# A change to a kernel

A Trainium2 kernel in Tile. Each change is traced through the code before it is run; then its result is given, and at the end why.

## The inputs

From the reference program:

~~~python
kernel_name = 'mk_gps_d1_gnn_r8_d510b8'
~~~

The reference program's inputs, by name, type and shape:

~~~text
x: float32 [2500, 512]
src: int32 [42500]
dst: int32 [42500]
edge_type_8: int32 [42500]
L0_gnn_W_self: float32 [512, 512]
L0_gnn_b_self: float32 [512]
L0_gnn_W_rel: float32 [16, 512, 512]
L0_gnn_b_rel: float32 [16, 512]
L0_mix_qkv_w: float32 [1536, 512]
L0_mix_qkv_b: float32 [1536]
L0_mix_out_w: float32 [512, 512]
L0_mix_out_b: float32 [512]
L0_mix_ln_gamma: float32 [512]
L0_mix_ln_beta: float32 [512]
L0_ffn_Ins_tk: float32 [1, 16, 512]
L0_ffn_gate_w: float32 [512, 8]
L0_ffn_expert_w: float32 [8, 512, 512]
L0_ffn_expert_b: float32 [8, 512]
L0_ffn_gamma_w: float32 [8, 512]
L0_ffn_beta_w: float32 [8, 512, 512]
L0_ffn_rmod_w: float32 [512, 8]
~~~

## The kernel

This version passes the check below. Parts that the changes do not touch are left out, as marked.

~~~python
from contextlib import ExitStack, nullcontext
import concourse.bass as bass
import concourse.tile as tile
from concourse import mybir
from concourse.masks import make_identity, make_upper_triangular
from concourse._compat import with_exitstack
F32 = mybir.dt.float32
F32R = mybir.dt.float32r
F16 = mybir.dt.float16
I32 = mybir.dt.int32
AF = mybir.ActivationFunctionType
ALU = mybir.AluOpType
AX = mybir.AxisListType
ENG = mybir.EngineType
PSUM = bass.MemoryType.PSUM
DRAM = bass.MemoryType.DRAM
P = 128
N = 2500
D = 512
DC = D // P
NT = (N + P - 1) // P
NP = NT * P
LAST = N - (NT - 1) * P
G = 4
NG = NT // G
E2 = 42500
EP, EC = 125, 340
R = 8
HEADS = 8
NEX = 8
NI = 16
B = 32
NB = (N + B - 1) // B
Q = 5
CAP = Q * P
BT = P // B
NCH = NB * Q
NCOL = 400
FAR = 1 << 20
OUTSIDE = 1 << 20
BATCHES = ((0, 12), (12, NT))
STEP = (2.9, 3.35)
UB = 5
AHEAD = 6
PLACE = (1.04, 5.2)
SPLITS = 1
SPLIT = 48
EPS_LN = 1e-5
EPS_NORM = 1e-8
@with_exitstack
def gps_layer(ctx: ExitStack, tc: tile.TileContext, a: dict, out: bass.AP):
    nc = tc.nc
    ctx.enter_context(tc.manual_schedule(engines={ENG.PE, ENG.DVE, ENG.Activation, ENG.SP}))
    const = ctx.enter_context(tc.tile_pool(name="const", bufs=1))
    dram = ctx.enter_context(tc.tile_pool(name="dram", bufs=1, space=DRAM))
    table = [dram.tile([R * N, D], F32, name=f"table{h}") for h in range(2)]
    ent = [dram.tile([P * NCOL, 2], I32, name="ent0"), dram.tile([E2 + CAP, 2], I32, name="ent1")]
    raw0 = dram.tile([E2, 2], I32, name="raw0")
    acc_d = dram.tile([NP, D], F32, name="acc_d")
    base_d = dram.tile([NP, D], F32, name="base_d")
    bias_d = dram.tile([NEX, D], F32, name="bias_d")
    ident = const.tile([P, P], F32, name="ident")
    make_identity(nc, ident)
    eps_ln = const.tile([P, 1], F32, name="eps_ln")
    nc.gpsimd.memset(eps_ln, EPS_LN)
    ones = const.tile([P, P], F32, name="ones")
    nc.gpsimd.memset(ones, 1.0)
    before = const.tile([P, P], F32, name="before")
    make_upper_triangular(nc, before, val=1.0, diag=False)
    iota = const.tile([P, P], F32, name="iota")
    lane_id = const.tile([P, 1], F32, name="lane_id")
    rev = const.tile([P, NEX], F32, name="rev")
    gate = const.tile([P, DC, NEX], F32, name="gate")
    lng = const.tile([P, DC], F32, name="lng")
    lnb = const.tile([P, DC], F32, name="lnb")
    gam_b = const.tile([P, NEX], F32, name="gam_b")
    rgam_b = const.tile([P, NEX], F32, name="rgam_b")
    mv_all = const.tile([P, NT, 2], F32, name="mv_all")
    rstd_all = const.tile([P, NT], F32, name="rstd_all")
    rstd1 = const.tile([P, NT], F32, name="rstd1")
    murstd = const.tile([P, NT], F32, name="murstd")
    iota_h = const.tile([P, B], F32, name="iota_h")
    flag = const.tile([1, 1], I32, name="flag")
    es_x = ExitStack()
    xn_pool = es_x.enter_context(tc.tile_pool(name="xnT", bufs=1, side="right"))
    lists = [(const, xn_pool)[h].tile([P, (NCOL, NCH)[h], 2], I32, name=f"list{h}")
             for h in range(2)]
    loc = [(const, xn_pool)[h].tile([P, NCH], F32, name=f"loc{h}") for h in range(2)]
    seg = ctx.enter_context(tc.tile_pool(name="seg", bufs=1))
    seg2 = ctx.enter_context(tc.tile_pool(name="seg2", bufs=2))
    seg_ps = ctx.enter_context(tc.tile_pool(name="seg_ps", bufs=2, space=PSUM))
    msgs = [seg.tile([P, 2, D], F32, name=f"msg{i}") for i in range(4)]
    def constants():
        nc.gpsimd.iota(lane_id, pattern=[[0, 1]], base=0, channel_multiplier=1,
                       allow_small_or_imprecise_dtypes=True)
        nc.gpsimd.iota(iota, pattern=[[1, P]], base=0, channel_multiplier=0,
                       allow_small_or_imprecise_dtypes=True)
        nc.gpsimd.iota(rev, pattern=[[-1, NEX]], base=NEX, channel_multiplier=0,
                       allow_small_or_imprecise_dtypes=True)
        for t in loc:
            nc.gpsimd.iota(t, pattern=[[B, NB], [0, Q]], base=0, channel_multiplier=0,
                           allow_small_or_imprecise_dtypes=True)
        for t in msgs:
            nc.gpsimd.memset(t, 0.0)
        nc.sync.dma_start(gate, a["gate"])
        nc.sync.dma_start(lng, a["ln_g"])
        nc.sync.dma_start(lnb, a["ln_b"])
    def rows_of(j):
        return P if j < NT - 1 else LAST
    def tile_of(v, j):
        return v[j * P:(j + 1) * P, :]
    def stats(pool, x, mv):
        st = pool.tile([P, 6], F32, name="st")
        nc.vector.bn_stats(st, x)
        nc.vector.bn_aggr(mv, st)
    def std(r, var):
        nc.scalar.activation(r, var, AF.Sqrt, bias=eps_ln)
    def load_x(t, j):
        if rows_of(j) < P:
            nc.gpsimd.memset(t, 0.0)
        nc.sync.dma_start(t[:rows_of(j), :], a["x"][j * P:j * P + rows_of(j), :])
    def high(hi, x):
        nc.scalar.copy(hi, x)
    def low(lo, x, hi):
        nc.vector.tensor_sub(lo, x, hi.bitcast(F32))
    def product(ps, lhs, rhs, stop=True):
        (lh, ll), (rh, rl) = lhs, rhs
        for c in range(DC):
            nc.tensor.matmul(ps, lh(c), rh(c), start=(c == 0), stop=False,
                             skip_group_check=not stop)
            nc.tensor.matmul(ps, lh(c), rl(c), start=False, stop=False, skip_group_check=not stop)
        for c in range(DC):
            nc.tensor.matmul(ps, ll(c), rh(c), start=False, stop=stop and c == DC - 1,
                             skip_group_check=not stop)
    def together(i, group, reason):
        tc.declare_no_dep(i.ins, group=group, reason=reason)
        tc.add_to_no_dep_group(group, i.ins)
    ends, beside = [], []
    now = {"half": None, "tails": False, "heads": False, "scan": True, "summed": 0, "based": 0,
           "placing": None, "ffn": False, "gather": None, "room": 0.0, "credit": 0.0}
    END = object()
    def tick(us, end=None):
        todo = ends[:]
        ends.clear()
        for f in todo:
            g = f()
            if callable(g):
                ends.append(g)
        if end is not None:
            ends.append(end)
        for it in beside[:]:
            if next(it, END) is END:
                beside.remove(it)
        if now["placing"] is not None:
            now["room"] += us / PLACE[now["half"] is not None]
            while now["room"] >= 1.0:
                now["room"] -= 1.0
                if next(now["placing"], END) is END:
                    now["placing"] = None
                    break
        if now["half"] is not None:
            now["credit"] += us
            while now["credit"] >= STEP[now["half"]]:
                now["credit"] -= STEP[now["half"]]
                next(summing, END)
    def drain():
        while beside or ends:
            tick(0.0)
    def wait(n):
        for _ in range(n):
            yield
    def sort_messages(sp, sp2, pp):
        src = xn_pool.tile([EP, EC], I32, name="src")
        dst = sp.tile([EP, EC], I32, name="dst")
        nxt = sp.tile([EP, EC], I32, name="nxt")
        rel = sp.tile([EP, EC], I32, name="rel")
        def grid(v):
            return v.rearrange("(p c) -> p c", c=EC)
        halves = sp.tile([P, NB + 1], F32, name="halves")
        nc.gpsimd.iota(halves, pattern=[[1, NB + 1]], base=0, channel_multiplier=0,
                       allow_small_or_imprecise_dtypes=True)
        nc.gpsimd.memset(nxt, FAR)
        nc.gpsimd.memset(lists[0][:, :, 0], OUTSIDE)
        nc.gpsimd.memset(lists[0][:, :, 1], FAR)
        nc.sync.dma_start(src, grid(a["src"]))
        nc.sync.dma_start(dst, grid(a["dst"]))
        nc.sync.dma_start(rel, grid(a["rel"]))
        body = E2 - EC
        nc.sync.dma_start(nxt[:EP - 1, :], grid(a["dst"][1:1 + body]))
        nc.sync.dma_start(nxt[EP - 1:EP, :EC - 1],
                          a["dst"][1 + body:].rearrange("(p c) -> p c", p=1))
        yield from wait(3)
        down = sp.tile([EP, EC], F32, name="down")
        t = down.bitcast(I32)
        buckets = []
        for h, to in enumerate((src, dst)):
            nc.vector.tensor_single_scalar(t, to, 5, op=ALU.arith_shift_right)
            b = sp.tile([EP, EC], F16, name=f"bucket{h}")
            nc.vector.tensor_copy(b, t)
            buckets.append(b)
            yield
        count = sp.tile([EP, 2 * NB + 2], F32, name="count")
        earlier = sp.tile([EP, NB + 1 - SPLIT], F32, name="earlier")
        nc.vector.tensor_single_scalar(halves, halves, 0.5, op=ALU.subtract)
        def signs(h, b, to):
            sign = sp.tile([EP, EC], F16, name="sign")
            nc.scalar.activation(sign, buckets[h], AF.Sign, bias=halves[:EP, b:b + 1],
                                 scale=-1.0, accum_out=to)
        rank = sp.tile([EP, EC], F16, name="rank")
        for b in range(SPLIT):
            nc.vector.tensor_scalar(rank, buckets[0], float(b), None, op0=ALU.is_equal,
                                    op1=ALU.add, accum_out=count[:, b:b + 1])
            if b % 3 == 2:
                for k in range(b // 3 * 2, min(b // 3 * 2 + 2, NB + 1 - SPLIT)):
                    signs(0, SPLIT + k, earlier[:, k:k + 1])
                yield
        nc.vector.tensor_sub(count[:, SPLIT:NB], earlier[:, 1:], earlier[:, :-1])
        nc.vector.tensor_single_scalar(count[:, SPLIT:NB], count[:, SPLIT:NB], 0.5, op=ALU.mult)
        yield
        sums = pp.tile([P, 512], F32, name="sums")
        tot, pre = sums[:, :2 * NB + 2], sums[:EP, 256:256 + NB]
        nc.tensor.matmul(pre, before[:EP, :EP], count[:, :NB], start=True, stop=True)
        yield
        base = sp.tile([EP, NB], F32, name="base")
        nc.vector.tensor_copy(base, pre)
        entries = []
        for h, (to, of) in enumerate(((src, dst), (dst, src))):
            e = (xn_pool, sp)[h].tile([EP, EC, 2], I32, name=f"entry{h}")
            nc.vector.scalar_tensor_tensor(e[:, :, 0], rel, float(N), of, op0=ALU.mult,
                                           op1=ALU.add)
            nc.vector.tensor_copy(e[:, :, 1], to)
            entries.append(e)
            yield
        nc.sync.dma_start(ent[0].rearrange("(p c) o -> p c o", p=P), lists[0])
        nc.sync.dma_start(ent[1][E2:, :].rearrange("(p c) o -> p c o", p=P),
                          lists[0][:, :Q, :])
        for h, to in enumerate((raw0[:, :], ent[1][:E2, :])):
            nc.sync.dma_start(to.rearrange("(p c) o -> p c o", p=EP), entries[h])
        nc.vector.tensor_tensor(down, dst, nxt, op=ALU.is_gt)
        nc.vector.tensor_reduce(count[:, 2 * NB + 1:], down, AX.X, ALU.add)
        done = []
        def windows():
            nc.tensor.matmul(tot, ones[:EP, :], count, start=True, stop=True)
            yield
            total = sp.tile([P, 2 * NB + 2], F32, name="total")
# ... lines 246 to 248 left out
            starts = sp.tile([1, NB + 1], I32, name="starts")
            nc.vector.tensor_copy(starts, s[0:1, :])
            worst = sp.tile([P, NB], F32, name="worst")
            nc.vector.tensor_sub(worst, s[:, 1:], s[:, :NB])
            nc.vector.tensor_tensor(worst, worst, total[:, :NB], op=ALU.max)
            bad = sp.tile([P, 1], F32, name="bad")
# ... lines 255 to 271 left out
            other = sp.tile([P, NCH], F32, name="other")
# ... lines 273 to 282 left out
        for cols, n in ((slice(0, half), 3), (slice(half, EC), 2)):
            rk = rank[:, cols]
            for b0 in range(0, NB, n):
                bs = range(b0, min(b0 + n, NB))
                hots, ats = [], []
                for b in bs:
                    hots.append(sp2.tile([EP, half], F16, name="hot", bufs=4))
                    nc.vector.tensor_single_scalar(hots[-1], buckets[0][:, cols], float(b),
                                                   op=ALU.is_equal)
                for b, hot in zip(bs, hots):
                    ats.append(sp2.tile([EP, half], F16, name="at", bufs=4))
# ... lines 294 to 324 left out
    def places(place, entry):
        for c in range(EC):
            with tc.issue_after(now["gather"].ins) if now["gather"] else nullcontext():
                i = nc.gpsimd.indirect_dma_start(
                    out=ent[0][:, :],
                    out_offset=bass.IndirectOffsetOnAxis(ap=place[:, c:c + 1], axis=0),
                    in_=entry[:, c, :], in_offset=None)
            together(i, "scatter", "each entry has a place of its own")
            yield
    def hot_of(h, t):
        nb = min(BT, NB - t * BT)
        hot = seg2.tile([P, BT * Q, B], F32, name="hot")
        wide = [P, nb * Q, B]
        at = loc[h][:, t * BT * Q:t * BT * Q + nb * Q]
        nc.vector.tensor_tensor(hot[:, :nb * Q], iota_h.unsqueeze(1).to_broadcast(wide),
                                at.unsqueeze(2).to_broadcast(wide), op=ALU.is_equal)
        return hot
# ... lines 342 to 355 left out
    def sums(h, begin, done):
        hot, took = hot_of(h, 0), gather(h, 0, 0)
        yield
        for t in range(NT):
            nb = min(BT, NB - t * BT)
            ps = seg_ps.tile([P, D], F32, name="sum")
# ... lines 362 to 378 left out
    def own_product(t, ps):
        s = slice(t * P, (t + 1) * P)
        product(ps, (lambda c: xh[:, c, s], lambda c: xl[:, c, s]),
                (lambda c: own["h"][:, c, :], lambda c: own["l"][:, c, :]), stop=False)
        return True
    def store_first(t, ps, rows, more):
        s = seg2.tile([P, D], F32, name="s")
        nc.vector.tensor_add(s, ps, own["b"])
        nc.sync.dma_start(tile_of(acc_d, t), s)
    def load_first(t, ps):
        s = seg2.tile([P, D], F32, name="s")
        nc.sync.dma_start(s, tile_of(acc_d, t))
        own[t] = s
    def add_second(t, ps, rows, more):
        s = own.pop(t)
        nc.vector.tensor_add(s[:rows], s[:rows], ps[:rows])
        now["summed"] = t + 1
        if t >= now["based"]:
            nc.sync.dma_start(tile_of(acc_d, t), s)
            return
        u = rt.tile([P, D], F32, name="u", bufs=UB)
        nc.sync.dma_start(u, tile_of(base_d, t))
        return lambda: meet(t, s, u)
    def batch_of(t):
        return [t < t1 for _, t1 in BATCHES].index(True)
    def meet(t, s, u):
        i = batch_of(t)
        nc.vector.scalar_tensor_tensor(u, s, 0.0, u, op0=ALU.max, op1=ALU.add)
        nc.sync.dma_start(tile_of(xx_d[i], t - BATCHES[i][0]), u)
        beside.append(look(t, u))
    def all_sums():
        yield from sums(1, own_product, store_first)
        now["tails"] = True
        while now["half"] != 0:
            yield
        yield from sums(0, load_first, add_second)
        now["heads"] = True
    summing = all_sums()
    def sum_all(fl):
        with tc.If(fl > 0), tc.tile_pool(name="gen", bufs=1) as gp, \
                tc.tile_pool(name="gen_ps", bufs=2, space=PSUM) as pp:
            acc = gp.tile([P, NT, D], F32, name="acc")
            nc.sync.dma_start(acc, acc_d.rearrange("(t p) d -> p t d", p=P))
            with tc.For_i(0, EC, 1) as i:
                for h in range(2):
                    e = gp.tile([EP, 2], I32, name=f"e{h}")
                    lst = (raw0, ent[1])[h][:E2, :].rearrange("(c p) o -> c p o", p=EP)
                    nc.sync.dma_start(e, lst[bass.ds(i, 1)].rearrange("c p o -> (c p) o"))
                    m = gp.tile([EP, D], F32, name=f"m{h}")
# ... lines 428 to 430 left out
                    to = gp.tile([EP, 1], F32, name=f"to{h}")
                    nc.vector.tensor_copy(to, e[:, 1:2])
                    for t in range(NT):
                        hot = gp.tile([EP, P], F32, name=f"hot{h}", bufs=2)
                        nc.vector.tensor_scalar(hot, iota[:EP, :], float(t * P), to, op0=ALU.add,
                                                op1=ALU.is_equal)
                        ps = pp.tile([P, D], F32, name="gps")
# ... lines 438 to 440 left out
    def ffn_constants():
        with tc.tile_pool(name="fc", bufs=1) as fp, \
                tc.tile_pool(name="fc_ps", bufs=1, space=PSUM) as pp:
            ins = fp.tile([NI, D], F32, name="ins")
            nc.sync.dma_start(ins, a["ins"])
            rmod = fp.tile([P, DC, NEX], F32, name="rmod")
            nc.sync.dma_start(rmod, a["rmod"])
            gammas = fp.tile([P, DC, NEX], F32, name="gammas")
            nc.sync.dma_start(gammas, a["gammas"])
            eb = fp.tile([P, 2, D], F32, name="eb")
# ... lines 451 to 453 left out
            frac = fp.tile([NI, P], F32, name="frac")
            nc.vector.memset(frac, 1.0 / NI)
            yield from wait(3)
            ps = pp.tile([P, DC, P], F32, name="fps")
# ... lines 458 to 460 left out
            mean = fp.tile([P, DC, P], F32, name="mean")
            nc.scalar.copy(mean, ps)
            yield
            for w, to in ((rmod, rgam_b), (gammas, gam_b)):
                ps = pp.tile([P, NEX], F32, name="fps")
# ... lines 466 to 471 left out
            def fetch(k):
                h, c, d = k // 8, k % DC, slice(k // DC % 2 * 256, k // DC % 2 * 256 + 256)
                w = fp.tile([P, 4, 256], F32, name="beta", bufs=4)
                nc.sync.dma_start(
                    w, a["beta_w"][4 * h:4 * h + 4, :, c, d].rearrange("e p d -> p e d"))
                pieces.append((h, c, d, w))
            for k in range(18):
                if k < 16:
                    fetch(k)
                if k >= 2:
                    h, c, d, w = pieces[k - 2]
                    if c == 0 and d.start == 0:
                        bet[h] = pp.tile([P, D], F32, name="bet")
# ... lines 485 to 501 left out
    def residual(j, x, mp):
        u = mp.tile([P, D], F32, name="u")
        nc.vector.scalar_tensor_tensor(u, x, rstd1[:, j:j + 1], own["ob"], op0=ALU.mult,
                                       op1=ALU.add)
        nc.sync.dma_start(tile_of(base_d, j), u)
    def second_norm(g, tiles, mp, ps_of):
        xs = tiles()
        mv = mp.tile([P, G, 2], F32, name="mv")
        rstd = mp.tile([P, G], F32, name="rstd")
# ... lines 511 to 528 left out
        zh = rp2.tile([P, DC, G * P], F32R, name="wh")
        zl = rp2.tile([P, DC, G * P], F32R, name="wl")
        z_of[g] = zh, zl
        last = None
        for c in range(DC + 1):
            if last is not None:
                low(*last)
            if c < DC:
# ... lines 537 to 540 left out
                z = mp.tile([P, G * P], F32, name="z")
# ... lines 542 to 547 left out
    rp2 = es_w.enter_context(tc.tile_pool(name="rw2", bufs=2))
    xh = xn_pool.tile([P, DC, NP], F32R, name="xh")
    xl = xn_pool.tile([P, DC, NP], F32R, name="xl")
    def query_weights():
# ... lines 552 to 554 left out
        own["ob"] = own["pool"].tile([P, D], F32, name="ownb")
# ... lines 556 to 560 left out
        own["qh"] = wh = own["pool"].tile([P, DC, D], F32R, name="ownh")
        own["ql"] = wl = own["pool"].tile([P, DC, D], F32R, name="ownl")
        yield from split_weights(wh, wl, 0, own["stage"])
    def split_weights(wh, wl, i, stage):
        w = stage()
        for c in range(DC):
            nc.scalar.dma_start(w[c], a["qkv_w"][:, c, i * D:(i + 1) * D])
        yield from wait(2)
        for c in range(DC):
            high(wh[:, c], w[c])
            low(wl[:, c], w[c], wh[:, c])
            if c % 2:
                yield
    def transforms():
        with tc.tile_pool(name="rw", bufs=1, side="right") as rp, \
                tc.tile_pool(name="rh", bufs=3, side="right") as hp, \
                tc.tile_pool(name="rel_ps", bufs=3, space=PSUM) as pp:
            ready = {}
            def weights(k):
# ... lines 580 to 583 left out
                w = rp.tile([P, DC, D], F32, name="w")
                for c in range(DC):
                    nc.scalar.dma_start(w[:, c], w_d[:, c])
                b = (rp if k < 2 * R else pool).tile([P, D], F32, name=f"{kind}b",
                                                              bufs=2 if k < 2 * R else 1)
                nc.scalar.dma_start(b, b_d.partition_broadcast(P))
                wh = pool.tile([P, DC, D], F32R, name=f"{kind}h")
                wl = pool.tile([P, DC, D], F32R, name=f"{kind}l")
# ... lines 592 to 602 left out
            def transform(k):
                wh, wl, b = ready.pop(k)
                def store(h, j2):
                    to = table[1 if k < R else 0]
                    r0 = (k % R) * N + j2 * 2 * P
                    full = 2 if j2 < NT // 2 - 1 else 1
                    nc.sync.dma_start(
                        to[r0:r0 + full * P, :].rearrange("(t p) d -> p t d", p=P),
                        h[:, :full, :])
                    if full < 2:
                        nc.sync.dma_start(to[r0 + P:r0 + P + LAST, :], h[:LAST, 1, :])
                for j in range(NT):
                    if j % 2 == 0:
                        h = hp.tile([P, 2, D], F32, name="h")
                    s = slice(j * P, (j + 1) * P)
                    ps = pp.tile([P, D], F32, name="ps")
                    product(ps, (lambda c: xh[:, c, s], lambda c: xl[:, c, s]),
                            (lambda c: wh[:, c, :], lambda c: wl[:, c, :]))
                    def end(h=h, ps=ps, j=j):
                        if now["scan"]:
                            nc.scalar.copy(h[:, j % 2, :], ps)
                            nc.gpsimd.tensor_add(h[:, j % 2, :], h[:, j % 2, :], b)
                        else:
                            nc.vector.tensor_add(h[:, j % 2, :], ps, b)
                        if j % 2:
                            store(h, j // 2)
# ... lines 629 to 631 left out
            sorting = sort_messages(
                es_s.enter_context(tc.tile_pool(name="sort", bufs=1)),
                es_s.enter_context(tc.tile_pool(name="sort2", bufs=2)),
                es_s.enter_context(tc.tile_pool(name="sort_ps", bufs=1, space=PSUM)))
            with tc.tile_pool(name="ln", bufs=3) as lp, \
                    tc.tile_pool(name="ln_ps", bufs=2, space=PSUM) as lpp:
                xs, tps = {}, {}
                def nodes1(j):
                    if j < NT:
                        xs[j] = lp.tile([P, D], F32, name="xt", bufs=6)
                        load_x(xs[j], j)
                def nodes2(j):
                    if j < NT:
                        stats(lp, xs[j], mv_all[:, j, :])
                        std(rstd_all[:, j:j + 1], mv_all[:, j, 1:2])
                def nodes3(j):
                    if j < NT:
                        r = rstd_all[:, j:j + 1]
                        nc.vector.reciprocal(r, r)
                        nc.vector.tensor_scalar(xs[j], xs[j], mv_all[:, j, 0:1], r,
                                                op0=ALU.subtract, op1=ALU.mult)
                def nodes4(j):
                    if j < NT:
                        x = xs.pop(j)
                        ps = tps[j] = lpp.tile([P, DC, P], F32, name="tps")
                        for c in range(DC):
                            nc.tensor.transpose(ps[:, c, :], x[:, c * P:(c + 1) * P], ident)
                        high(xh[:, :, j * P:(j + 1) * P], ps)
                def nodes5(j):
                    if j < NT:
                        s = slice(j * P, (j + 1) * P)
                        low(xl[:, :, s], tps.pop(j), xh[:, :, s])
                def nodes():
                    for j in range(NT):
                        nodes5(j + 1)
                        nodes4(j + 2)
                        nodes3(j + 3)
                        nodes2(j + 4)
                        nodes1(j + 6)
                        yield
# ... lines 672 to 706 left out
            own["pool"] = es_w.enter_context(tc.tile_pool(name="own", bufs=1))
            def stage():
                w = rp.tile([P, DC, D], F32, name="w")
                return [w[:, c] for c in range(DC)]
            own["stage"] = stage
            es_z = ExitStack()
            for k in range(R, 2 * R):
# ... lines 714 to 725 left out
                else:
                    w = rp.tile([P, DC, D], F32, name="w")
                    zp = es_z.enter_context(tc.tile_pool(name="z0", bufs=2))
                    zpp = es_z.enter_context(tc.tile_pool(name="z0_ps", bufs=1, space=PSUM))
                    own["norm"] = second_norm(
                        0, lambda: [w[:, jj, :] for jj in range(G)], zp,
                        lambda: zpp.tile([P, G * P], F32, name="ps"))
# ... lines 733 to 748 left out
    wp = es_q.enter_context(tc.tile_pool(name="mixw", bufs=1, side="right"))
    q_of, qh_of, ql_of = {}, {}, {}
    def queries_tile(dt):
        return wp.tile([P, DC, G * P], dt, name="q", bufs=NG)
    ksd = wp.tile([P, DC, 64], F32, name="ksd")
    sel = wp.tile([P, NG, P], F32R, name="sel")
    EARLY = 3
    rec = {}
    wo = {}
    def normalizers(part, mp, pp):
        groups = (range(EARLY), range(EARLY, NG))[part]
        ps = pp.tile([P, G * P], F32, name="ps")
# ... lines 761 to 767 left out
        hi, lo = rec[part] = [wp.tile([P, G * P], F32R, name=f"rec{2 * part + n}")
                              for n in range(2)]
        r = mp.tile([P, G * P], F32, name="kv1")
# ... lines 771 to 777 left out
    def weighted(g, pool, ps_of, n):
        hi, lo = rec[0 if g < EARLY else 1]
        for c in range(DC):
# ... lines 781 to 784 left out
            def end(c=c, ps=ps):
                if c == 0:
                    qh_of[g] = (pool.tile([P, DC, G * P], F32R, name="qh", bufs=1) if g % 2
                                else spare[:, 1])
                    ql_of[g] = queries_tile(F32R) if g else spare[:, 0]
                q, qh, ql = q_of[g][:, c, :], qh_of[g], ql_of[g]
                nc.vector.tensor_mul(q, q, ps)
                high(qh[:, c, :], q)
                return lambda: low(ql[:, c, :], q, qh[:, c, :])
# ... lines 794 to 796 left out
    def queries_keys_values():
        with tc.tile_pool(name="qkvw", bufs=1) as kw, tc.tile_pool(name="mix2", bufs=2) as mp, \
                tc.tile_pool(name="mix_ps", bufs=4, space=PSUM) as pp, \
                tc.tile_pool(name="kv_ps", bufs=1, space=PSUM) as kp:
            bq = kw.tile([P, DC], F32, name="bq")
            nc.sync.dma_start(bq, a["q_b"])
            b_of = [None]
            for i in (1, 2):
                t = kw.tile([P, D], F32, name=f"b{i}")
                nc.sync.dma_start(t, a["qkv_b"][i * D:(i + 1) * D].partition_broadcast(P))
                b_of.append(t)
            bq1 = kw.tile([P, DC], F32, name="bq1")
            nc.vector.tensor_single_scalar(bq1, bq, 1.0, op=ALU.add)
            bqn = kw.tile([P, DC], F32, name="bqn")
            nc.vector.tensor_single_scalar(bqn, bq, -1.0, op=ALU.mult)
            w_of = [(own["qh"], own["ql"])]
            for i, pool in ((1, wp), (2, kw)):
                w_of.append([pool.tile([P, DC, D], F32R, name=f"w{i}{n}") for n in "hl"])
            kvb = kw.tile([P, DC, P], F32, name="kvb")
            nc.vector.memset(kvb, 0.0)
            nc.vector.memset(ksd, 0.0)
            row = kw.tile([P, 32], F32, name="row")
# ... lines 819 to 821 left out
            kvps = kp.tile([P, DC, P], F32, name="kvps")
            ksps = kp.tile([P, DC], F32, name="ksps")
            beside.append(split_weights(*w_of[1], 1, lambda: [
                mp.tile([P, D], F32, name=f"kv{1 + c % 2}") for c in range(DC)]))
            beside.append(split_weights(*w_of[2], 2, lambda: [
                wp.tile([P, D], F32, name=f"rec{c}") for c in range(DC)]))
            def update(j, k, v):
                rows = rows_of(j)
                for c in range(DC):
                    cs = slice(c * P, (c + 1) * P)
                    flags = dict(start=(j == 0 and c == 0), stop=(j == NT - 1 and c == DC - 1),
                                 skip_group_check=True)
                    nc.tensor.matmul(kvps[:, c, :], v[:rows, cs], k[:rows, cs], **flags)
                    nc.tensor.matmul(ksps[:, c:c + 1], k[:rows, cs], ones[:rows, 0:1], **flags)
            late = []
            def norm(g):
                beside.append(second_norm(
                    g, lambda: [mp.tile([P, D], F32, name="xt", bufs=G) for _ in range(G)], mp,
                    lambda: pp.tile([P, G * P], F32, name="ps")))
            def queries(g):
# ... lines 842 to 844 left out
                for c in range(DC):
                    ps = pp.tile([P, G * P], F32, name="ps")
# ... lines 847 to 849 left out
                    def end(ps=ps, c=c, g=g):
                        to = q_of[g][:, c, :]
                        ex = mp.tile([P, G * P], F32, name="ex")
                        nc.scalar.activation(ex, ps, AF.Relu, bias=bqn[:, c:c + 1], scale=-1.0)
                        nc.scalar.activation(to, ps, AF.Identity, bias=bq1[:, c:c + 1])
                        nc.scalar.activation(ex, ex, AF.Exp, scale=-1.0)
                        return lambda: nc.vector.tensor_tensor(to, to, ex, op=ALU.max)
                    tick(2.6, end)
            def keys_values(g):
                zh, zl = z_of[g]
                for jj in range(G):
                    s = slice(jj * P, (jj + 1) * P)
                    kv = []
                    for i in (1, 2):
                        ps = pp.tile([P, D], F32, name="ps")
# ... lines 865 to 867 left out
                        t = mp.tile([P, D], F32, name=f"kv{i}")
                        kv.append(t)
                        def end(ps=ps, i=i, t=t):
                            nc.vector.tensor_add(t, ps, b_of[i])
                            if i == 1:
                                ex = mp.tile([P, D], F32, name="ex")
                                nc.scalar.activation(ex, t, AF.Relu, scale=-1.0)
                                nc.scalar.activation(ex, ex, AF.Exp, scale=-1.0)
                                return lambda: nc.vector.scalar_tensor_tensor(
                                    t, t, 1.0, ex, op0=ALU.add, op1=ALU.max)
# ... lines 878 to 885 left out
            def finish():
                w = []
                for c in range(DC):
                    t = mp.tile([P, D], F32, name="xt", bufs=G)
# ... lines 890 to 901 left out
                wo["h"] = woh = wp.tile([P, DC, D], F32R, name="w1h")
                wo["l"] = wol = wp.tile([P, DC, D], F32R, name="w1l")
                for c in range(DC):
                    ps = pp.tile([P, D], F32, name="ps")
                    nc.tensor.matmul(ps, kvb[:, c, :], w[c], start=True, stop=True)
                    def end(ps=ps, c=c):
                        high(woh[:, c, :], ps)
                        low(wol[:, c, :], ps, woh[:, c, :])
# ... lines 910 to 933 left out
    es_w.close()
    chunks = [(2 * (min(t1 * P, N) - t0 * P) + NEX * (P - 1)) // P for t0, t1 in BATCHES]
    xx_d = [dram.tile([(t1 - t0) * P, D], F32, name=f"xx{i}") for i, (t0, t1) in enumerate(BATCHES)]
    ys = [dram.tile([c * P, D], F32, name=f"ys{i}") for i, c in enumerate(chunks)]
    ew_pool = ctx.enter_context(tc.tile_pool(name="ew", bufs=DC))
    ew = [ew_pool.tile([P, NEX, D], F32, name="e") for c in range(DC - 1)]
    spare = ew_pool.tile([P, 2, DC, G * P], F32R, name="e")
    rt = ctx.enter_context(tc.tile_pool(name="route", bufs=2))
    top_w = rt.tile([P, NT, 2], F32, name="top_w", bufs=1)
    top_at = rt.tile([P, NT, 2], F32, name="top_at", bufs=1)
    top_hit = rt.tile([P, NT, 2, NEX], F32, name="top_hit", bufs=1)
    top_row = rt.tile([P, NT, 2], I32, name="top_row", bufs=1)
    node = rt.tile([P, NT], F32, name="node", bufs=1)
    valid = rt.tile([P, 1], F32, name="valid", bufs=1)
    biases = rt.tile([P, D], F32R, name="biases", bufs=1)
    cnt = rt.tile([P, NEX], F32, name="cnt", bufs=1)
    for t0, t1 in BATCHES:
        nc.gpsimd.iota(node[:, t0:t1], pattern=[[P, t1 - t0]], base=0,
                       channel_multiplier=1, allow_small_or_imprecise_dtypes=True)
    nc.gpsimd.memset(valid, 0.0)
    nc.gpsimd.memset(valid[:LAST], 1.0)
    rt_ps = ctx.enter_context(tc.tile_pool(name="route_ps", bufs=1, space=PSUM))
    logits = rt_ps.tile([P, 512], F32, name="logits")
    plans = {}
    WIDE = 2 * max(t1 - t0 for t0, t1 in BATCHES)
    def small(name, w=NEX, dt=F32):
        return rt.tile([P, w], dt, name=name, bufs=1)
    def look(t, x):
        mv = rt.tile([P, 2], F32, name="mv")
        rstd = rt.tile([P, 2], F32, name="rstd")
# ... lines 964 to 966 left out
        z = rt.tile([P, D], F32, name="z")
        normalize(z, x, mv, rstd)
        yield
        ps = rt_ps.tile([P, DC, P], F32, name="tps", bufs=2)
# ... lines 971 to 973 left out
        fT = rt.tile([P, DC, P], F32, name="fT", bufs=1)
# ... lines 975 to 980 left out
    def normalize(z, x, mv, rstd):
        nc.vector.reciprocal(rstd[:, 0:1], rstd[:, 0:1])
        nc.vector.scalar_tensor_tensor(rstd[:, 1:2], mv[:, 0:1], -1.0, rstd[:, 0:1],
                                       op0=ALU.mult, op1=ALU.mult)
        nc.scalar.activation(z, x, AF.Identity, bias=rstd[:, 1:2], scale=rstd[:, 0:1])
    def router():
        for g in range(NG):
# ... lines 988 to 993 left out
            def over(t):
                return t.unsqueeze(2).to_broadcast(group)
            def many(name, n=1, dt=F32):
                return rt.tile([P, n, G, NEX], dt, name=name, bufs=1)
# ... lines 998 to 1031 left out
            place, pick = many("place")[:, 0], many("pick", 2)
            if ts[0] == BATCHES[i][0]:
                nc.vector.memset(cnt, 0.0)
            for t in range(G):
# ... lines 1036 to 1039 left out
            nc.vector.tensor_reduce(at, pick, AX.X, ALU.add)
            if ts[-1] + 1 == BATCHES[i][1]:
                yield from plan(i)
    shares = {}
    def shares_of(g):
        ts = slice(g * G, g * G + G)
        both = rt.tile([P, G, 2, NEX], F32, name="pick", bufs=1)
# ... lines 1047 to 1049 left out
        share = rt.tile([P, G, 4, NEX], F32R, name="share", bufs=1)
# ... lines 1051 to 1054 left out
        ps = rt_ps.tile([P, DC, P], F32, name="tps", bufs=2)[:, 0, :]
        nc.tensor.transpose(ps, share.bitcast(F32).rearrange("p t n e -> p (t n e)"), ident)
        yield
        shares[g] = rt.tile([P, P], F32R, name="shares", bufs=3)
        nc.scalar.copy(shares[g], ps)
        yield
    def plan(i):
        while not now["ffn"]:
            yield
        t0, t1 = BATCHES[i]
        n = small("n")
        ni = small("ni", NEX, I32)
# ... lines 1067 to 1080 left out
        first = rt.tile([P, D], F32, name="z")[:, :w * NEX].rearrange("p (t e) -> p t e", e=NEX)
        nc.vector.tensor_mul(first, hits, end.unsqueeze(1).to_broadcast([P, w, NEX]))
        row = fp.tile([P, WIDE], F32, name="row", bufs=1)[:, :w]
# ... lines 1084 to 1089 left out
        tps = logits[0:1, k + 64:k + 128]
        nc.tensor.matmul(tps, ex, ident[:, :64], start=True, stop=True)
        lane_i = fp.tile([P, WIDE], I32, name="lane_i", bufs=1)[:, :w]
        lane = fp.tile([P, WIDE], F32, name="lane", bufs=1)[:, :w]
        col = fp.tile([P, WIDE], F32, name="col", bufs=1)[:, :w]
# ... lines 1095 to 1102 left out
        table_i = rt.tile([1, 64], I32, name="plan")
        nc.vector.tensor_copy(table_i, tps)
        nq = chunks[i]
        its = fp.tile([P, 64], F32, name="its", bufs=1)[:, :nq]
        nc.vector.memset(its, 0.0)
        hots, part = [], None
        for x0 in range(0, w + 6, 3):
# ... lines 1110 to 1118 left out
            for x in range(x0, min(x0 + 3, w)):
                left = fp.tile([P, P], F16, name="left", bufs=6)
                nc.vector.tensor_scalar(left, iota, lane[:, x:x + 1], None, op0=ALU.is_equal)
                right = fp.tile([P, 64], F16, name="right", bufs=6)
# ... lines 1123 to 1129 left out
        who = rt.tile([P, 64], I32, name="who")
# ... lines 1131 to 1134 left out
    def expert_loads():
        for c in range(DC - 1):
            for e in range(0, NEX, 2):
                nc.scalar.dma_start(ew[c][:, e:e + 2], a["expert_w"][e:e + 2, :, c].rearrange("e p d -> p e d"))
                yield from wait(2)
    def projection():
        with tc.tile_pool(name="mixo", bufs=2, side="right") as mp, \
                tc.tile_pool(name="mixo_ps", bufs=2, space=PSUM) as pp:
            for _ in weighted(0, mp, lambda: pp.tile([P, G * P], F32, name="proj"), 2):
                tick(0.9)
            def others():
                for g in range(1, NG):
                    yield from weighted(
                        g, mp, lambda: pp.tile([P, G * P], F32, name="wide", bufs=1), 1)
# ... lines 1149 to 1151 left out
            for g in range(NG):
                qh, ql = qh_of.pop(g), ql_of.pop(g)
                for jj in range(G):
                    j = g * G + jj
                    s = slice(jj * P, (jj + 1) * P)
                    u = rt.tile([P, D], F32, name="u", bufs=UB)
                    nc.sync.dma_start(u, tile_of(base_d, j))
                    acc = None
                    if j < now["summed"]:
                        acc = mp.tile([P, D], F32, name="acc", bufs=3)
                        nc.sync.dma_start(acc, tile_of(acc_d, j))
                    ps = pp.tile([P, D], F32, name="proj")
                    product(ps, (lambda cc: qh[:, cc, s], lambda cc: ql[:, cc, s]),
                            (lambda cc: wo["h"][:, cc, :], lambda cc: wo["l"][:, cc, :]))
                    def end(ps=ps, j=j, u=u, acc=acc):
                        nc.vector.scalar_tensor_tensor(u, ps, murstd[:, j:j + 1], u,
                                                       op0=ALU.subtract, op1=ALU.add)
                        now["based"] = j + 1
                        if acc is None and j >= now["summed"]:
                            nc.sync.dma_start(tile_of(base_d, j), u)
                            return
                        if acc is None:
                            acc = mp.tile([P, D], F32, name="acc", bufs=3)
                            nc.sync.dma_start(acc, tile_of(acc_d, j))
                        return lambda: meet(j, acc, u)
# ... lines 1177 to 1183 left out
    ewh_pool = ctx.enter_context(tc.tile_pool(name="ewh", bufs=1, side="right"))
    ewh, ewl = [None] * DC, [None] * DC
    for c in range(2):
        ewh[c], ewl[c] = [ewh_pool.tile([P, NEX, D], F32R, name=f"e{c}{n}") for n in "hl"]
    fp = ctx.enter_context(tc.tile_pool(name="ffn", bufs=2))
    now["ffn"] = True
    pp = ctx.enter_context(tc.tile_pool(name="ffn_ps", bufs=2, space=PSUM))
    def expert_biases():
        x = fp.tile([P, D], F32, name="x", bufs=4)
# ... lines 1193 to 1196 left out
        at = small("lane_at", 1, I32)
        nc.vector.tensor_copy(at, lane_id)
        nc.vector.tensor_single_scalar(at, at, 24, op=ALU.bitwise_and)
        nc.vector.tensor_single_scalar(is_low, at, 8.0, op=ALU.is_equal)
        yield from wait(2)
        hi = fp.tile([P, D], F32R, name="x", bufs=4)
# ... lines 1203 to 1210 left out
    def expert_splits():
        yield from expert_biases()
        for c in range(DC):
            if c >= 2:
                ewh[c] = ew_pool.tile([P, NEX, D], F32R, name="e")
                ewl[c] = ew_pool.tile([P, NEX, D], F32R, name="e")
            for e in range(NEX):
                if c < DC - 1:
                    w = ew[c][:, e]
                else:
                    w = fp.tile([P, D], F32, name="x", bufs=4)
# ... lines 1222 to 1229 left out
    def feed(i, q):
        x = fp.tile([P, D], F32, name="x", bufs=4)
# ... lines 1232 to 1235 left out
        mv = fp.tile([P, 2], F32, name="mv")
        rstd = fp.tile([P, 2], F32, name="rstd")
# ... lines 1238 to 1242 left out
        ps = pp.tile([P, DC, P], F32, name="tps", bufs=1)
# ... lines 1244 to 1246 left out
        zh = fp.tile([P, DC, P], F32R, name="zh")
        zl = fp.tile([P, DC, P], F32R, name="zl")
# ... lines 1249 to 1252 left out
    LEAD = 6
    def finish(i):
        def fetch(j):
            rows = rows_of(j)
            x = rt.tile([P, D], F32, name="u", bufs=UB)
            nc.sync.dma_start(x, tile_of(xx_d[i], j - BATCHES[i][0]))
            y = msgs[j % len(msgs)]
            for n in range(2):
# ... lines 1261 to 1263 left out
            ps = rt_ps.tile([P, DC, P], F32, name="tps", bufs=2).rearrange("p c q -> p (c q)")
# ... lines 1265 to 1267 left out
            return x, y, ps
        t0, t1 = BATCHES[i]
        got = {t0: fetch(t0), t0 + 1: fetch(t0 + 1)}
        yield
# ... lines 1272 to 1286 left out
    beside.append(splits)
    todo = [(i, q) for i in range(len(BATCHES)) for q in range(chunks[i])]
    started = 0
    for k, (i, q) in enumerate(todo):
# ... lines 1291 to 1300 left out
        ps = pp.tile([P, D], F32, name="ps")
# ... lines 1302 to 1304 left out
        def end(ps=ps, i=i, q=q):
            y = fp.tile([P, D], F32, name="y")
            nc.scalar.copy(y, ps)
            nc.sync.dma_start(ys[i][q * P:(q + 1) * P, :], y)
            if q == chunks[i] - 1:
                beside.append(finish(i))
# ... lines 1311 to 1313 left out
def kernel(**inputs):
# ... lines 1315 to 1317 left out
    def chunks(w):
        w = w.reshape(*w.shape[:-2], DC, P, w.shape[-1])
        return np.swapaxes(w, -3, -2)
    def columns(v):
        return v.reshape(DC, P).T
# ... lines 1323 to 1350 left out
    for name, v in laid.items():
        v = np.ascontiguousarray(v)
        arrays[f"in_{name}"] = v
        aps[name] = nc.dram_tensor(f"in_{name}", v.shape, mybir.dt.from_np(v.dtype),
                                   kind="ExternalInput").ap()
    out = nc.dram_tensor("out_0", (N, D), F32, kind="ExternalOutput").ap()
# ... lines 1357 to 1360 left out
~~~

## The check

Each version is built for the chip and then run in the instruction-level simulator with its race detector on. The run must end, and the outputs must be finite and agree with the reference within bounds. A version can fail by a data race, a semaphore race, a deadlock, NaN or inf, wrong values, a read of memory that it has not written, or a refusal by the build. The simulator fills memory that was never written with NaN and refuses most reads of bytes that still belong to an earlier tile. Tile gives a tile its slot at its first write; tiles of one tag take their slots in the order in which the code first writes them, while other ready work may be reordered; a deadlock over slots is found when the kernel is built.

## Change 1, to the kernel above

~~~diff
--- before.py
+++ after.py
@@ -38,7 +38,7 @@
 NCOL = 400
 FAR = 1 << 20
 OUTSIDE = 1 << 20
-BATCHES = ((0, 12), (12, NT))
+BATCHES = ((0, 8), (8, NT))
 STEP = (2.9, 3.35)
 UB = 5
 AHEAD = 6
~~~

### Trace

1. The diff has one hunk: `BATCHES` goes from `((0, 12), (12, NT))` to `((0, 8), (8, NT))`. It touches `chunks`, `xx_d`, `ys`, `WIDE`, the `node` iotas, `batch_of`, the `meet` store, the router's `cnt` reset and `plan` call, the widths inside `plan`, `todo`, and `finish`. No pool tag, engine or semaphore is named by it.

2. Constants. N = 2500 gives NT = 20, LAST = 2500 - 19*128 = 68, NG = 5. The batches are now tiles 0..7 and 8..19. The router acts on groups of G = 4, with `if ts[0] == BATCHES[i][0]` and `if ts[-1] + 1 == BATCHES[i][1]`. Group 0 starts at 0, group 1 ends at 8, group 2 starts at 8, group 4 ends at 20. Does either test miss? It does not: 8 is a multiple of 4, so `cnt` is cleared at groups 0 and 2 and `plan` runs after groups 1 and 4.

3. Chunk counts. Batch 0: (2*1024 + 8*127)//128 = 3064//128 = 23. Batch 1: (2*(2500-1024) + 1016)//128 = 3968//128 = 31. Before they were 4088//128 = 31 and 2944//128 = 23. Can the entries overflow? Eight experts, each padded by at most 127 rows, need at most floor((2T + 8*127)/128) chunks, which is the formula. The total remains 54.

4. DRAM extents. `xx_d[0]` has 1024 rows and `xx_d[1]` 1536. `meet` stores to `tile_of(xx_d[i], t - BATCHES[i][0])`. Tile 7 goes to rows 896..1023 of the first; tile 8 gives `batch_of` = 1 and row 0; tile 19 goes to rows 1408..1535. All in bounds, and `finish` fetches with the same subtraction.

5. Node ids. The iota runs per batch with pattern `[[P, t1 - t0]]` and base 0, so ids are local: 0..1023, then 0..1535. All 20 columns of `node` are covered by `node[:, 0:8]` and `node[:, 8:20]`. Could a larger id lose precision in the F16 one-hots? The largest local id was 1535 and is still 1535, below 2048.

6. Widths in `plan`. `WIDE = 2 * max(8, 12)` = 24, as before. Batch 0 has w = 16, batch 1 w = 24; `[:, :w]` fits. `first` takes w*NEX = 192 of the 512 columns of `z`. `its` takes `nq` = 31 of 64. The `x0` loop runs range(0, 22, 3), 8 trips, then range(0, 30, 3), 10 trips. No SBUF tile grows. The definition of `k` for `logits[0:1, k + 64:k + 128]` is left out, so its slice for batch 1 cannot be checked.

7. Does the partial tile matter? Tile 19 remains in the last batch, and `valid[:LAST]` is independent of the split. The lines applying it are left out; its local index moves from 7 to 11, within the node range.

8. Router order. `plan(0)` spins in `while not now["ffn"]`, so the router now stops after group 1 rather than group 2. Groups 2..4 and the longer `plan(1)` must be emitted while batch 0 runs, with 23 chunks in place of 31. Is the plan of batch 1 used before it exists? The loop's lines 1291 to 1300 are left out. Some gate on the plan is needed for batch 0 as well, since `plan(0)` cannot proceed until `now["ffn"] = True`; whether the gate is per batch is not visible. This is the main residual risk.

9. Slots. `shares` has bufs=3. Batch 0 now needs groups 0 and 1, batch 1 groups 2, 3 and 4: 2 then 3 rather than 3 then 2. Share 3 takes the slot of share 0, which `finish(0)` must have read; share 4 takes that of share 1. Group 2 moves to the second batch. Where `shares_of` is called is left out. `plan` and `who` have two slots for two plans.

10. `finish(0)` is appended at q = 22 and covers 8 tiles, beside 31 chunks of batch 1. `msgs[j % 4]` cycles with j = 0..7, then 8..19 in `finish(1)`, so the reuse period is the same. `finish(1)` begins after the last chunk. `tps` has two slots, and `got` holds two from the start; a `shares_of` between those needs a release whose emission point is not printed. No visible line produces a cycle.

11. Weighing. The split swaps the two batch sizes, and every printed extent is derived from `BATCHES`. The riskiest new access is the use of `xx_d[1]` and its plan by batch 1's earlier chunks; the store index `t - BATCHES[i][0]` closes the addressing. A slot deadlock from the changed interleaving ranks first among possible failures, with wrong values behind it. The forecast is a pass.

Verdict before the run: it passes the check (chance of passing: 69 in 100).

### Result

The version passed the check.

## Why change 1 passed

A near version deadlocked:

~~~text
DeadlockException: Deadlock detected!
Tile plan_16854 (needed by I-16855, InstTensorCopy from kernel.py::1104) is waiting for a slot of tag 'plan' (without tag= or offset=, a tile's tag is its name) of pool 'route' (bufs=2); all of that tag's slots are held by plan_15381, plan_15896.
Tile x_16888 (needed by I-16891, InstDMACopy from kernel.py::1232) is waiting for a slot of tag 'x' (without tag= or offset=, a tile's tag is its name) of pool 'ffn' (bufs=4); all of that tag's slots are held by x_16638, x_16687, x_16767, x_16825.
[cut]
~~~

From that version to this one:

~~~diff
--- before.py
+++ after.py
@@ -39,5 +39,5 @@
 FAR = 1 << 20
 OUTSIDE = 1 << 20
-BATCHES = ((0, 8), (8, 16), (16, NT))
+BATCHES = ((0, 8), (8, NT))
 STEP = (2.9, 3.35)
 UB = 5
~~~

The tightest place is the two-slot tag `plan`: `table_i = rt.tile([1, 64], I32, name="plan")` in pool `route`, whose default is `bufs=2`. One such tile is taken per batch in `plan(i)`. With `BATCHES = ((0, 8), (8, NT))` there are two batches, so `plan` is called after the groups that end with tiles 7 and 19, and each call's first write finds a free slot. `who`, with the same default, also gets two tiles.

The near version has three batches. Its message shows a third tile, plan_16854, needed by the InstTensorCopy (`nc.vector.tensor_copy(table_i, tps)`), waiting while plan_15381 and plan_15896 hold both slots. At the same time x_16888, needed by an InstDMACopy into tag `x` of pool `ffn`, waits behind four held tiles. Likely the third plan is emitted before the chunk work that would release an earlier plan, and that work in turn needs an `x` slot; the cut message and the left-out chunk loop do not show the whole cycle. Dropping the third batch removes the third claim on `plan`.

The remaining move of the split is sound: 8 is a multiple of G = 4, so both router tests hit, and `xx_d`, `chunks` and `WIDE` are derived from `BATCHES`.

On a chip. No chip run of this version is shown, and a pass in the simulator leaves that open.

The trace in hindsight. The forecast was right, and step 9 names the deciding count: "`plan` and `who` have two slots for two plans". It gave that half a line and spent the rest on `shares`; step 11 then ranked a slot deadlock as the first possible failure without naming the tag. Steps 2 to 5 recount correctly: 3064//128 = 23, 3968//128 = 31, 54 in all, 1024 and 1536 rows. Step 6's widths 16 and 24 and its 8 and 10 trips also hold. Steps 8 and 10, and the `shares` part of 9, rested on left-out lines; the pass settles their doubts about gating and slot cycles, as well as the `logits` slice of step 6, for this split in the simulator.

To carry over. When a change alters the list of batches, count the tiles that each batch takes from every fixed-size tag, here `plan` with two slots, and compare that count with `bufs` before checking the derived shapes and the alignment of the split with the group size.
